# A change to a kernel

A Trainium2 kernel in raw Bass. Each change is traced through the code before it is run; then its result is given, and at the end why.

## The inputs

From the reference program:

~~~python
kernel_name = 'mk_prb_d1_jaxref_r8_5d4ddb'
_drawn_inputs = setup_inputs
def setup_inputs(seed: int=0):
    np.random.seed(seed)
    _w = jnp.asarray
    def _L0_attn_setup():
        import jax, jax.numpy as jnp
        import numpy as np
        B, S, D = (2, 256, 128)
        H, DH = (16, 64)
        SCALE = DH ** (-0.5)
        key = jax.random.key(seed)
        ks = jax.random.split(key, 5)
        def w(k, shape):
            return jax.random.normal(k, shape, dtype=jnp.float32) * 0.02
        return {'x': jax.random.normal(ks[0], (B, S, D), dtype=jnp.float32), 'Wq': w(ks[1], (D, H * DH)), 'Wk': w(ks[2], (D, H * DH)), 'Wv': w(ks[3], (D, H * DH)), 'Wo': w(ks[4], (H * DH, D)), 'bo': jnp.zeros((D,), dtype=jnp.float32)}
    _L0_attn_in = _L0_attn_setup()
    def _L0_ffn_setup():
        import jax, jax.numpy as jnp
        import numpy as np
        B, T, D, E = (4, 128, 128, 8)
        HD = 4 * D
        key = jax.random.key(seed)
        k1, k2, k3, k4 = jax.random.split(key, 4)
        std = 0.5 * D ** (-0.5)
        bound = 3.0 ** 0.5 * std
        x = jax.random.normal(k1, (B, T, D), dtype=jnp.float32)
        router_w = jax.random.normal(k2, (E, D), dtype=jnp.float32) * 0.02
        expert_fc = jax.random.uniform(k3, (E, D, HD), dtype=jnp.float32, minval=-bound, maxval=bound)
        expert_proj = jax.random.normal(k4, (E, D, HD), dtype=jnp.float32) * 0.02
        return {'x': x, 'router_w': router_w, 'expert_fc': expert_fc, 'expert_proj': expert_proj}
    _L0_ffn_in = _L0_ffn_setup()
    _d = {'L0_attn_x': _L0_attn_in['x'], 'L0_attn_Wq': _L0_attn_in['Wq'], 'L0_attn_Wk': _L0_attn_in['Wk'], 'L0_attn_Wv': _L0_attn_in['Wv'], 'L0_attn_Wo': _L0_attn_in['Wo'], 'L0_attn_bo': _L0_attn_in['bo'], 'L0_ffn_router_w': _L0_ffn_in['router_w'], 'L0_ffn_expert_fc': _L0_ffn_in['expert_fc'], 'L0_ffn_expert_proj': _L0_ffn_in['expert_proj']}
    _x0 = _d['L0_attn_x']
    _d['L0_attn_x'] = jax.random.normal(jax.random.fold_in(jax.random.key(seed), 1), (1, 2048, 128), dtype=_x0.dtype)
    del _x0
    return _d
def setup_inputs(seed=0):
    import zlib
    import numpy as np
    out = dict(_drawn_inputs(seed))
    spreads = {'L0_attn_bo': (0.0, 0.316)}
    factors = {'L0_attn_Wq': 8.0, 'L0_attn_Wk': 8.0, 'L0_attn_Wv': 8.0, 'L0_attn_Wo': 8.0}
    for name, (base, spread) in spreads.items():
        noise = np.random.default_rng([zlib.crc32(name.encode()), seed]).standard_normal(out[name].shape)
        drawn = base * np.exp(spread * noise) if base else spread * noise
        out[name] = jnp.asarray(drawn.astype(out[name].dtype))
    for name, factor in factors.items():
        out[name] = (out[name] * factor).astype(out[name].dtype)
    return out
~~~

## The kernel

This version passes the check below. Parts that the changes do not touch are left out, as marked.

~~~python
from contextlib import ExitStack
import numpy as np
import concourse.bass as bass
from concourse import mybir
F32 = mybir.dt.float32
F32R = mybir.dt.float32r
U32 = mybir.dt.uint32
I32 = mybir.dt.int32
ALU = mybir.AluOpType
ACT = mybir.ActivationFunctionType
AX = mybir.AxisListType
S, D, H, DH = 2048, 128, 16, 64
E, HD = 8, 512
P = 128
NT = S // P
QB = 512
JB = S // QB
TB = QB // P
PAIRS = H // 2
NB = PAIRS * JB
NC = HD // P
SCALE = DH ** -0.5
EPS = 1e-5
class Lin:
    def __init__(self, off, coef=0, i=None):
        self.off, self.coef, self.i = off, (coef if i is not None else 0), i
    def __add__(self, k):
        return Lin(self.off + k, self.coef, self.i)
    def __sub__(self, k):
        return self + (-k)
    def __floordiv__(self, k):
        assert self.coef % k == 0
        return Lin(self.off // k, self.coef // k, self.i)
    def __mod__(self, k):
        assert self.coef % k == 0
        return self.off % k
    def place(self, a, r=0):
        v = a * self.off + r
        return v if self.i is None else self.i * (a * self.coef) + v
    def times(self, a, r=0):
        assert self.i is None or a * self.off + r >= 1
        return self.place(a, r)
def wait(eng, sem, value):
    if isinstance(value, int) and value <= 0:
        return
    eng.wait_ge(sem, value)
def address(eng, value):
# ... lines 48 to 65 stand in the diff
        def sb(name, shape, dt=F32):
            return ctx.enter_context(nc.sbuf_tensor(name, shape, dt))
        def sem(name):
            return ctx.enter_context(nc.semaphore(name))
        def bank(name, n=1):
            return ctx.enter_context(nc.psum_tensor(name, [P, n * QB], F32))
        Y = sb("Y", [P, NT, D])
        xT, xhi, xlo = sb("xT", [P, S]), sb("xhi", [P, S], F32R), sb("xlo", [P, S], F32R)
        ident, ones = sb("ident", [P, P]), sb("ones", [P, P])
        own = [slice(0, DH), slice(DH, P)]
# ... lines 76 to 84 stand in the diff
        wo_s = [sb(f"wo{k}", [P, D]) for k in range(2)]
        EX = [[sb(f"ex{h}{k}", [P, QB]) for k in range(SLOTS)] for h in range(2)]
        acc = [[sb(f"acc{h}{k}", [P, QB]) for k in range(2)] for h in range(2)]
        xn = V[1]
        back = xT[:, :].rearrange("p (t d) -> p t d", d=D)
        halves, mean_var = sb("halves", [P, NT, 6]), sb("mean_var", [P, NT, 2])
        std, rstd = sb("std", [P, NT]), sb("rstd", [P, NT])
        bob, eps = sb("bob", [P, D]), sb("eps", [P, 1])
        rw = sb("rw", [P, E])
        top, slot = sb("top", [P, NT]), sb("slot", [P, NT], U32)
        tiles_of, end, first_tile = (sb(n_, [P, E]) for n_ in ("tiles_of", "end", "first_tile"))
        owner, owner_i = sb("owner", [P, TILES]), sb("owner_i", [P, TILES], I32)
# ... lines 97 to 109 left out
        on = osb
        mx, nm = sb("mx", [P, 2, UNITS]), sb("nm", [P, 2, 2 * TB])
        mrow = sb("mrow", [2 * TB, P], F32R)
        MB_all, SB_all = bank("MB", 3), bank("SB", 3)
        MB, SB = ([a[:, k * QB:(k + 1) * QB] for k in range(3)] for a in (MB_all, SB_all))
        OB, XB = bank("OB"), bank("XB")
        t_s, t_m, t_pv, t_q, t_k, t_v, t_den, t_wo, t_nm = (
            sem(f"t_{n}") for n in ("s", "m", "pv", "q", "k", "v", "den", "wo", "nm"))
        a_e, a_o, a_q, a_k, a_w, a_v, a_nm, a_den = (
            [sem("a_e0"), sem("a_e1")], *(sem(f"a_{n}") for n in ("o", "q", "k", "w", "v", "nm", "den")))
        v_m, v_nm, v_q, v_k, v_w, v_rd, v_y = (
            sem(f"v_{n}") for n in ("m", "nm", "q", "k", "w", "rd", "y"))
        sums = [[sem(f"sum{h}_{k}") for k in range(2)] for h in range(2)]
        g_on, g_k0, a_k0, d_one = sem("g_on"), sem("g_k0"), sem("a_k0"), sem("d_one")
        d_x, d_c = [sem(f"d_x{j}") for j in range(JB)], sem("d_c")
        v_half, v_mv, a_std, v_rs, v_xn, t_x, a_x, g_lo, g_y, g_i, g_z = (sem(n_) for n_ in (
            "v_half", "v_mv", "a_std", "v_rs", "v_xn", "t_x", "a_x", "g_lo", "g_y", "g_i", "g_z"))
        a_q0 = sem("a_q0")
        t_lg, t_rk, v_r, v_mask, v_slot, v_own, d_sort = (
            sem(n_) for n_ in ("t_lg", "t_rk", "v_r", "v_mask", "v_slot", "v_own", "d_sort"))
# ... lines 130 to 136 stand in the diff
        v_y0 = sem("v_y0")
        d_out = sem("d_out")
        QD, KD = 6 * 16, 6 * 16
        def unit(n, kt, h):
            g = UNITS + 2 * kt + h + LEAD
            return n + g // UNITS, g % UNITS
        def units(n, kt, h):
            g = 2 * kt + h
            if n.off == 0 and g < 2 * (LEAD - MIDDLE):
                return [(n + 1, MIDDLE + 2 * g), (n + 1, MIDDLE + 2 * g + 1)] if g < LEAD - MIDDLE else \
# ... lines 147 to 175 stand in the diff
            for n in range(1, NB):
                block(Lin(n))
            last()
# ... lines 179 to 195 stand in the diff
            return a.unsqueeze(2).to_broadcast([P, a.shape[1], n])
        def under(a, n):
            return a.unsqueeze(1).to_broadcast([P, n, a.shape[1]])
        def has_tile(n):
            return TILE0 <= n.off < TILE0 + TILES
        with nc.Block() as block:
            @block.sync
            def _(sp):
# ... lines 204 to 208 left out
                def load_wo(pair):
                    rows = bass.ds(address(sp, pair.place(P)), P)
                    if pair.i is not None or pair.off:
                        wait(sp, t_wo, pair.times(JB, 1 - JB))
                    sp.dma_start(wo_s[pair % 2][:, :], wo[rows, :]).then_inc(d_wo[pair % 2], 16)
# ... lines 214 to 232 stand in the diff
                    for h in range(2):
                        copy(K1[0][h][other[h], q], K1[0][h][own[h], q], d_k0[c])
# ... lines 235 to 245 stand in the diff
                    e = sp.value_load(owner_i[0:1, bass.ds(r.place(1), 1)], min_val=0, max_val=E - 1)
                    sp.dma_start(tok[:, :], sorted_x[bass.ds(r.place(P), P), :]).then_inc(d_tile, 16)
                    sp.dma_start(w1[:, :], fc[bass.ds(e, 1), :, :].rearrange("e d h -> d (e h)")).then_inc(d_tile, 16)
                    sp.dma_start(w2[:, :, :], projT[bass.ds(e, 1), :, :].rearrange("e (c p) d -> p (e c) d", p=P))\
                      .then_inc(d_tile, 16)
                def store_tile(r):
                    wait(sp, a_res, r.times(1, 1))
                    sp.dma_start(sorted_y[bass.ds(r.place(P), P), :], res[:, :]).then_inc(d_res, 16)
                def first():
# ... lines 255 to 257 left out
                    load_w(Lin(0))
# ... lines 259 to 263 left out
                    load_w(Lin(1))
                    load_wo(Lin(0))
                    sp.wait_ge(d_q0, 32)
                    sp.wait_ge(a_q0, 1)
                    sp.sem_inc(d_q[0], QD)
                    for c in range(JB):
                        sp.wait_ge(d_k0[c], 32)
                    sp.wait_ge(g_k0, 2 * JB)
# ... lines 272 to 278 stand in the diff
                    sp.dma_start(sorted_x.rearrange("(r p) d -> p r d", p=P), under(res[:, :], TILES)).then_inc(d_res, 16)
                    place_max(Lin(0))
                def one(n):
                    pair = n // JB
                    if n % JB == 1:
                        if before(n, NB - 2 * JB):
                            load_w(pair + 2)
# ... lines 286 to 295 stand in the diff
                    if spread[1]:
# ... lines 297 to 308 stand in the diff
                        sp.wait_ge(v_y, NB - JB + j + 1)
                        sp.wait_ge(v_back, j + 1)
                        sp.dma_start(chunk(ov, j), chunk(Y, j)).then_inc(d_out, 16)
                    for q in range(TB):
                        k = NT - TB + q
                        sp.wait_ge(v_y, NB + q)
# ... lines 315 to 318 left out
            def _(pool):
                def add(n, kt, h):
                    a, done = acc[h][n % 2], sums[h][n % 2]
                    wait(pool, a_e[h], n.times(NT, kt + 1))
                    if kt == 1:
                        src = EX[h][0]
                    else:
                        wait(pool, done, added(n, kt - 1))
                        src = a
                    pool.tensor_tensor(a[:, :], src[:, :], EX[h][ex_slot(kt)][:, :], ALU.add).then_inc(done, 1)
# ... lines 329 to 337 left out
                def low_x(j):
                    q = slice(j * QB, (j + 1) * QB)
                    pool.wait_ge(a_x, j + 1)
                    pool.tensor_tensor(xlo[:, q], xT[:, q], xhi[:, q], ALU.subtract).then_inc(g_lo, 1)
                def low_k0(c):
                    q = slice(c * QB, (c + 1) * QB)
                    pool.wait_ge(a_k, c + 1)
                    for h in range(2):
                        pool.tensor_tensor(K2[0][h][own[h], q], EX[0][c][own[h], :], K1[0][h][own[h], q], ALU.subtract)                            .then_inc(g_k0, 1)
# ... lines 347 to 351 left out
                def fetch_results(ks):
                    pool.wait_ge(d_res, 16 * (TILES + 1))
                    pool.wait_ge(t_v, NB)
                    for k in ks:
                        pool.indirect_dma_start(back[:, k, :], None, sorted_y, indexed(k)).then_inc(d_back, 16)
                def first():
# ... lines 358 to 370 left out
                    for a, n, step, base in ((falling, E, -1, E), (tokens_in, NT, P, 0), (tile_no, TILES, 1, 0)):
                        ins = pool.iota(a[:, :], [[step, n]], base=base, channel_multiplier=0,
                                        allow_small_or_imprecise_dtypes=True)
                    ins.then_inc(g_i, 1)
                    pool.wait_ge(g_i, 6)
                    k_zeros, q_zeros = ([t[h][other[h], :] for t in ts for h in range(2)] for ts in (K2, Q2))
                    def zero(z):
                        pool.memset(z.bitcast(F32), 0.0).then_inc(g_z, 1)
                    for z in k_zeros[:2] + q_zeros[:2]:
                        zero(z)
                    pool.wait_ge(g_z, 4)
# ... lines 382 to 385 left out
                    pool.wait_ge(g_z, 6)
# ... lines 387 to 391 left out
                    for c in range(JB):
                        low_k0(c)
# ... lines 394 to 400 stand in the diff
                        pool.tensor_tensor(chunk(Y, j), chunk(Y, j), under(bob[:, :], TB), ALU.add).then_inc(g_y, 1)
                def one(n):
                    for kt in range(1, NT):
                        if kt == AT_ON and not (n.i is None and n.off == 0):
                            normalise(n - 1)
                        if kt == AT_UP + 1 and has_tile(n):
                            square(n - TILE0)
                        if on_pool(n, kt):
                            add(n, kt, 0)
                        add(n, kt, 1)
                        if (n.off, kt) in SORT:
                            sort_tokens((SORT.index((n.off, kt)),))
                        if (n.off, kt) in FETCH:
                            fetch_results((FETCH.index((n.off, kt)),))
                schedule(pool, first, one, lambda: None)
            @block.scalar
            def _(act):
                def exps(n, kt):
                    for h in range(2):
                        wait(act, t_s, n.times(2 * NT, 2 * kt + h + 1))
                        old = slot_before(n, kt)
# ... lines 422 to 428 stand in the diff
                    wait(act, t_q, pair.times(JB, -JB))
                    act.activation(whi[k][:, :, :], wraw[k][:, 0:2, :], ACT.Copy).then_inc(a_w, 1)
                def high_q(m):
                    wait(act, t_q, m.times(1, 1))
# ... lines 433 to 448 stand in the diff
                            wait(act, d_sort, 16 * NT)
                        wait(act, t_pv, pair.times(NT * JB, 1 - NT * JB))
                        act.activation(V[pair % 2][:, c * TB:(c + 1) * TB, :].rearrange("p t d -> p (t d)"), XB[:, :],
                                       ACT.Copy).then_inc(a_v, 1)
                def max_rows(m):
# ... lines 454 to 460 stand in the diff
                    wait(act, t_pv, n.times(NT, NT))
                    act.activation(osb[:, :], OB[:, :], ACT.Copy).then_inc(a_o, 1)
                def take_sums(n):
                    wait(act, t_den, n.times(1, 1))
                    act.activation(rd[:, :], XB[:, :], ACT.Copy).then_inc(a_den, 1)
                def root(j):
                    c = slice(j * TB, (j + 1) * TB)
# ... lines 468 to 470 left out
                def turned(j):
                    q = slice(j * QB, (j + 1) * QB)
                    act.wait_ge(t_x, j + 1)
                    act.activation(xhi[:, q], TX[j][:, :], ACT.Copy)
                    act.activation(xT[:, q], TX[j][:, :], ACT.Copy).then_inc(a_x, 1)
                def high_k0(c):
                    act.wait_ge(t_k, c + 1)
                    for h in range(2):
                        ins = act.activation(K1[0][h][own[h], c * QB:(c + 1) * QB], START[c][own[h], :], ACT.Copy)
                    ins.then_inc(a_k0, 1)
                    act.activation(EX[0][c][:, :], START[c][:, :], ACT.Copy).then_inc(a_k, 1)
                def high_q0():
                    act.wait_ge(t_q, 1)
                    for h in range(2):
                        ins = act.activation(Q1[0][h][own[h], :], START_Q[own[h], :], ACT.Copy, scale=SCALE)
                    ins.then_inc(a_q, 1)
                def copy_q0():
                    act.wait_ge(a_q, 1)
                    for h in range(2):
                        ins = act.activation(Q2[0][h][own[h], :], Q1[0][h][own[h], :], ACT.Copy)
                    ins.then_inc(a_q0, 1)
                def copy_tokens(r):
                    wait(act, t_tok, r.times(1, 1))
                    act.activation(tokT[:, :], XB[:, 0:P], ACT.Copy).then_inc(a_tok, 1)
                def rectify(r):
                    wait(act, t_up, r.times(1, 1))
                    act.activation(up[:, :], XB[:, :], ACT.Relu).then_inc(a_up, 1)
                def take_result(r):
                    wait(act, t_down, r.times(1, 1))
                    wait(act, d_res, r.times(16, 16))
                    act.activation(res[:, :], XB[:, 0:D], ACT.Copy).then_inc(a_res, 1)
                def first():
# ... lines 503 to 518 left out
                    for u in range(UNITS // 2):
                        if u == 5:
                            high_k0(3)
                        if u in BETWEEN:
                            kind, c = BETWEEN[u]
# ... lines 524 to 528 left out
                def one(n):
                    for kt in range(NT):
# ... lines 531 to 540 left out
                        if kt == 0 and n % JB == 0 and before(n, NB - JB):
                            split_w(n // JB + 1)
                        if kt == 0 and not (n.i is None and n.off == 0):
# ... lines 544 to 546 left out
                        if kt == AT_DEN and not (n.i is None and n.off == 0):
                            take_sums(n - 1)
                        if kt == AT_T and before(n, NB - 1):
                            max_rows(n + 1)
                schedule(act, first, one, lambda: take_o(Lin(NB - 1)))
            @block.vector
            def _(dve):
# ... lines 554 to 560 stand in the diff
                    dve.tensor_reduce(mx[:, 0, u:u + JB + 1:JB], PAIR[p % 2].rearrange("p (a k) -> p a k", a=2), AX.X,
                                      ALU.max).then_inc(v_m, 2)
                def minus_max(m):
                    wait(dve, v_m, m.times(UNITS, UNITS))
                    wait(dve, t_nm, m.times(1, -1))
                    dve.tensor_reduce(nm[:, m % 2, :], mx[:, m % 2, :].rearrange("p (a b) -> p a b", b=JB), AX.X,
                                      ALU.max, negate=True).then_inc(v_nm, 1)
                def add(n, kt):
                    a = acc[0][n % 2]
                    wait(dve, a_e[0], n.times(NT, kt + 1))
                    if kt == 1:
                        src = EX[0][0]
                    else:
                        wait(dve, sums[0][n % 2], added(n, kt - 1))
# ... lines 575 to 587 stand in the diff
                    dve.tensor_tensor(wlo[k][:, :, :], wraw[k][:, 0:2, :], whi[k][:, :, :], ALU.subtract).then_inc(v_w, 1)
                def statistics(j):
                    tiles = range(j * TB, (j + 1) * TB)
                    dve.wait_ge(d_x[j], 16)
                    for k in tiles:
                        ins = dve.bn_stats(halves[:, k, :], Y[:, k, :])
                    ins.then_inc(v_half, 1)
                    dve.wait_ge(v_half, j + 1)
                    for k in tiles:
                        ins = dve.bn_aggr(mean_var[:, k, :], halves[:, k, :])
                    ins.then_inc(v_mv, 1)
                def rows(j):
                    c = slice(j * TB, (j + 1) * TB)
# ... lines 601 to 603 left out
                    for k in range(j * TB, (j + 1) * TB):
                        ins = dve.tensor_scalar(xn[:, k, :], Y[:, k, :], mean_var[:, k, 0:1], rstd[:, k:k + 1],
                                                ALU.subtract, ALU.mult)
                    ins.then_inc(v_xn, 1)
# ... lines 608 to 614 stand in the diff
                def step(ins):
                    routed[0] += 1
                    ins.then_inc(v_r, 1)
                    dve.wait_ge(v_r, routed[0])
                def choose():
                    logit = XB[:, 0:NT * E].rearrange("p (t e) -> p e t", e=E)
# ... lines 621 to 623 left out
                    step(dve.tensor_reduce(top[:, :], by_tile, AX.X, ALU.max))
                    step(dve.tensor_tensor(pick[:, :, :], logit, under(top[:, :], E), ALU.is_equal))
                    step(dve.tensor_tensor(pick[:, :, :], pick[:, :, :], over(falling[:, :], NT), ALU.mult))
                    step(dve.tensor_reduce(top[:, :], pick[:, :, :].rearrange("p e t -> p t e"), AX.X, ALU.max))
                    dve.tensor_tensor(mask[:, :, :], pick[:, :, :], under(top[:, :], E), ALU.is_equal).then_inc(v_mask, 1)
                def rank(part):
                    if part == 0:
                        count_tokens()
                    elif part == 1:
                        first_tiles()
                    else:
                        find_slots()
# ... lines 636 to 646 left out
                def first_tiles():
# ... lines 648 to 652 left out
                    step(dve.scalar_tensor_tensor(out=place[:, :, :], in0=over(first_tile[:, :], NT), scalar=float(P),
                                                  in1=place[:, :, :], op0=ALU.mult, op1=ALU.add))
                def find_slots():
                    step(dve.tensor_tensor(place[:, :, :], place[:, :, :], mask[:, :, :], ALU.mult))
                    step(dve.tensor_reduce(top[:, :], place[:, :, :].rearrange("p e t -> p t e"), AX.X, ALU.add))
                    dve.tensor_copy(slot[:, :], top[:, :]).then_inc(v_slot, 1)
                def find_owners():
                    step(dve.tensor_tensor(past[:, :, :], over(tile_no[:, :], E), under(end[:, :], TILES), ALU.is_ge))
                    step(dve.tensor_reduce(owner[:, :], past[:, :, :], AX.X, ALU.add))
                    dve.tensor_scalar(owner_i[:, :], owner[:, :], float(E - 1), None, ALU.min).then_inc(v_own, 1)
                def take_back(j):
                    dve.wait_ge(d_back, 16 * NT)
                    dve.wait_ge(v_y, NB - 2)
# ... lines 666 to 676 stand in the diff
                    dve.reciprocal(rd[:, cols], rd[:, cols]).then_inc(v_rd, 1)
                def sum_up(n):
                    wait(dve, t_wo, n.times(1, 1))
                    if n.off == NB - 2:
                        dve.wait_ge(v_back, JB)
                    y = Y[:, (n % JB) * TB:(n % JB + 1) * TB, :].rearrange("p t d -> p (t d)")
                    dve.tensor_tensor(y, XB[:, :], y, ALU.add).then_inc(v_y, 1)
                def first():
# ... lines 685 to 687 left out
                    low_w(Lin(0))
# ... lines 689 to 694 left out
                    for p in range(UNITS // 2):
                        maxima_pair(p)
                        if p in BETWEEN:
                            kind, c = BETWEEN[p]
# ... lines 699 to 706 left out
                def one(n):
                    start = n.i is None and n.off == 0
                    for kt in range(NT):
# ... lines 710 to 712 left out
                        if kt == AT_NM and before(n, NB - 1):
                            minus_max(n + 1)
                        if kt in AT_KV and before(n, NB - JB):
                            kind, pair, c = kv_jobs(n)[AT_KV.index(kt)]
                            if kind == "k":
                                low_k(pair, c)
                        for m in q_jobs(n, kt):
# ... lines 720 to 740 stand in the diff
                            else:
                                sum_up(n - 1)
                def last():
                    def sum_head(q, h):
                        y = Y[:, NT - TB + q, :]
                        if h == 0:
                            dve.wait_ge(v_back, JB)
                            dve.wait_ge(t_wo, NB + q // 2)
                        else:
                            dve.wait_ge(v_y0, q + 1)
                        dve.scalar_tensor_tensor(out=y, in0=LAST[q // 2][h][:, q * P:(q + 1) * P], scalar=rd[:, 2 * q + h:2 * q + h + 1],
                                                 in1=y, op0=ALU.mult, op1=ALU.add).then_inc((v_y0, v_y)[h], 1)
                    dve.wait_ge(t_den, NB)
                    dve.reciprocal(rd[:, 0:2 * TB], XB[:, 0:2 * TB]).then_inc(v_rd, 1)
                    dve.wait_ge(v_rd, 2 * (NB - 1) + 1)
# ... lines 756 to 762 left out
            def _(pe):
# ... lines 764 to 781 left out
                def ranks():
# ... lines 783 to 787 left out
                    pe.matmul(XB[:, NT * E:2 * NT * E], ones[:, :], chosen, start=True, stop=True).then_inc(t_rk, 1)
                def turn_tokens(r):
                    take_spare(a_tok, r.times(1, 1))
                    wait(pe, d_tile, r.times(48, 48))
                    pe.transpose(XB[:, 0:P], tok[:, :], ident[:, :]).then_inc(t_tok, 1)
                def expert_up(r):
                    take_spare(a_up, r.times(1, 1))
                    wait(pe, a_tok, r.times(1, 1))
                    for c in range(NC):
                        mm = pe.matmul(XB[:, c * P:(c + 1) * P], w1[:, c * P:(c + 1) * P], tokT[:, :], start=True, stop=True)
                    mm.then_inc(t_up, 1)
                def expert_down(r):
                    take_spare(a_res, r.times(1, 1))
                    wait(pe, g_hid, r.times(1, 1))
                    for c in range(NC):
# ... lines 803 to 829 stand in the diff
                    for a in range(2):
                        u = ORDER[2 * p + a]
                        h, q, c = u // (TB * JB), u // JB % TB, u % JB
                        mm = pe.matmul(PAIR[p % 2][:, a * QB:(a + 1) * QB], Q1[0][h][:, q * P:(q + 1) * P],
                                       K1[0][h][:, c * QB:(c + 1) * QB], start=True, stop=True)
                    mm.then_inc(t_m, 2)
                def times_v(n, kt, tiles):
                    for h in range(2):
                        wait(pe, a_e[h], n.times(NT, kt + tiles))
                    if kt == 0:
                        wait(pe, a_o, n.times(1))
                        wait(pe, a_v, (n // JB).times(JB, JB))
                    for k in range(kt, kt + tiles):
                        for h in (0, 1) if (k - kt) % 2 == 0 else (1, 0):
                            mm = pe.matmul(OB[own[h], :], V[(n // JB) % 2][:, k, own[h]], EX[h][ex_slot(k)][:, :],
                                           start=(k == 0), stop=(k == NT - 1))
                    mm.then_inc(t_pv, tiles)
# ... lines 847 to 886 left out
                def turn_max(m):
                    if m.off == 0:
                        pe.wait_ge(a_k, JB)
# ... lines 890 to 894 left out
                    pe.transpose(bank[0:2 * TB, 0:P], nm[:, m % 2, :], ident[:, :]).then_inc(t_nm, 1)
                def first():
                    pe.wait_ge(g_i, 4)
                    def first_k(c):
# ... lines 899 to 901 left out
                        if c == 3:
                            pe.wait_ge(a_k, 1)
# ... lines 904 to 914 left out
                    pe.wait_ge(d_q0, 32)
                    for p in range(UNITS // 2):
# ... lines 917 to 921 left out
                        if p in BETWEEN:
                            kind, c = BETWEEN[p]
# ... lines 924 to 934 left out
                def one(n):
                    start = n.i is None and n.off == 0
                    for kt in range(NT):
# ... lines 938 to 943 left out
                        if has_tile(n):
                            if kt == AT_TOK:
                                turn_tokens(n - TILE0)
                            if kt == AT_UP:
                                expert_up(n - TILE0)
                            if kt == AT_DOWN:
                                expert_down(n - TILE0)
                        if kt in AT_KV and before(n, NB - JB):
                            make_kv(*kv_jobs(n)[AT_KV.index(kt)])
                        for m in q_jobs(n, kt):
                            make_q(m)
                        if kt == AT_WO and not start:
                            project(n - 1)
                        if kt == AT_T and before(n, NB - 1):
# ... lines 958 to 970 stand in the diff
                    take_spare(v_rd, 2 * (NB - 1) + 1)
                    for h in range(2):
                        wait(pe, sums[h][n % 2], added(n, NT - 1))
                    for q in range(TB):
                        for h in range(2):
                            mm = pe.matmul(XB[:, 2 * q + h:2 * q + h + 1], acc[h][n % 2][:, q * P:(q + 1) * P], ones[:, 0:1],
                                           start=True, stop=True)
                    mm.then_inc(t_den, 1)
                    pe.wait_ge(a_o, NB)
                    pe.wait_ge(v_m, UNITS * NB)
# ... lines 981 to 987 left out
def kernel(L0_attn_x, L0_attn_Wq, L0_attn_Wk, L0_attn_Wv, L0_attn_Wo, L0_attn_bo, L0_ffn_router_w, L0_ffn_expert_fc,
# ... lines 989 to 992 left out
    ins = {
# ... lines 994 to 997 left out
    ins = {n: np.ascontiguousarray(a) for n, a in ins.items()}
# ... lines 999 to 1003 left out
~~~

## The check

Each version is built for the chip and then run in the instruction-level simulator with its race detector on. The run must end, and the outputs must be finite and agree with the reference within bounds. A version can fail by a data race, a semaphore race, a deadlock, NaN or inf, wrong values, a read of memory that it has not written, or a refusal by the build. The simulator fills memory that was never written with NaN and refuses most reads of bytes that still belong to an earlier tile.

## Change 1, to the kernel above

~~~diff
--- before.py
+++ after.py
@@ -48,18 +48,19 @@
     return value if isinstance(value, int) else eng.snap(value)
 LEAD = 8
 UNITS = 2 * TB * JB
-SLOTS = 6
-BATCH = 4
-AT_DEN, AT_KV, AT_Q, AT_WO, AT_NM, AT_T = 4, (1, 9), 7, 11, 11, 12
-AT_INV, AT_ON = (4, 8), 9
-AT_TOK, AT_UP, AT_DOWN = 2, 3, 6
+SLOTS = 9
+BATCH = 8
+QS = 3
+AT_DEN, AT_KV, AT_Q, AT_WO, AT_NM, AT_T = 8, (1, 9), 5, 13, 11, 12
+AT_INV, AT_ON = 8, 10
+AT_TOK, AT_UP, AT_DOWN = 2, 3, 10
 TILES = NT + E - 1
 TILE0 = 3
-AT_Q2, AT_RANK = 2, 3
-AT_PLACE, AT_OWN = (4, 8, 12), (1, 12)
-SORT = [(0, kt) for kt in range(13, NT)] + [(1, kt) for kt in range(1, 14)]
+AT_RANK = 7
+AT_PLACE, AT_OWN = 8, (1, 0)
+SORT = [(0, kt) for kt in range(10, NT)] + [(1, kt) for kt in range(1, 11)]
 FETCH = [(n, kt) for n in (NB - 4, NB - 3) for kt in (2, 4, 6, 8, 11, 14)] + [(NB - 2, kt) for kt in range(1, 8, 2)]
-BACK = (12, 13, 14, 15)
+BACK = {14: (0, 1), 15: (2, 3)}
 assert FETCH[0][0] >= TILE0 + TILES and len(SORT) == len(FETCH) == NT
 def layer(nc, x, wq, wk, wv, wo, bo, router_wT, fc, projT, out):
     with ExitStack() as ctx:
@@ -76,9 +77,9 @@
         other = [slice(DH, P), slice(0, DH)]
         maxrow = [slice(DH, DH + 1), slice(0, 1)]
         K1, K2 = ([[sb(f"{n}_{k}{h}", [P, S], F32R) for h in range(2)] for k in range(2)] for n in ("K1", "K2"))
-        Q1, Q2 = ([[sb(f"{n}_{k}{h}", [P, QB], F32R) for h in range(2)] for k in range(JB)] for n in ("Q1", "Q2"))
+        Q1, Q2 = ([[sb(f"{n}_{k}{h}", [P, QB], F32R) for h in range(2)] for k in range(QS)] for n in ("Q1", "Q2"))
         V = [sb(f"V{k}", [P, NT, P]) for k in range(2)]
-        qhi, qlo, khi, klo = (sb(n, [P, QB], F32R) for n in ("qhi", "qlo", "khi", "klo"))
+        high, low = (sb(n, [P, QB], F32R) for n in ("high", "low"))
         wraw = [sb(f"wraw{k}", [P, 3, P]) for k in range(2)]
         whi = [sb(f"whi{k}", [P, 2, P], F32R) for k in range(2)]
         wlo = [sb(f"wlo{k}", [P, 2, P], F32R) for k in range(2)]
@@ -130,7 +131,7 @@
         d_tile, t_tok, t_up, t_down, a_tok, a_up, a_res, g_hid, d_res, d_back, v_back = (
             sem(n_) for n_ in ("d_tile", "t_tok", "t_up", "t_down", "a_tok", "a_up", "a_res", "g_hid", "d_res",
                                "d_back", "v_back"))
-        d_q, d_nm = ([sem(f"d_{n}{k}") for k in range(JB)] for n in ("q", "nm"))
+        d_q, d_nm = ([sem(f"d_{n}{k}") for k in range(QS)] for n in ("q", "nm"))
         d_k, d_w, d_wo = ([sem(f"d_{n}{k}") for k in range(2)] for n in ("k", "w", "wo"))
         d_k0 = [sem(f"d_k0{c}") for c in range(JB)]
         d_q0 = sem("d_q0_")
@@ -147,29 +148,48 @@
                     [(n + 1, LEAD + g)]
             m, u = unit(n, kt, h)
             return [(m, u)] if before(m, NB) else []
-        def in_ring(i):
-            return i if i < 2 else (i + 1) % 3
+        def bank_of(n, i):
+            return (UNITS * n.off + i) % 3
         def ring_before(n, i):
-            return (n - 1, {0: 29, 1: 30, 4: 31}[i]) if i in (0, 1, 4) else (n, i - (2 if i < 4 else 3))
+            return (n, i - 3) if i >= 3 else (n - 1, i - 3 + UNITS)
+        def on_dve(n):
+            k = n.off
+            if k == NB - 1:
+                return {t: [t] for t in range(1, NT)}
+            if k == NB - 2:
+                return {8: [5, 6], 12: [9, 10, 11, 12], 13: [13], 14: [14], NT: [15]}
+            if k == 0:
+                return {NT: [12, 13, 14, 15]}
+            if k == 1:
+                return {8: [4, 5, 6], NT: [12, 13, 14, 15]}
+            return {8: [5, 6], NT: [12, 13, 14, 15] if k >= FETCH[0][0] else [13, 14, 15]}
         def on_pool(n, kt):
-            if n.off == NB - 1 or (n.off == NB - 2 and kt >= 9):
-                return False
-            return kt % BATCH == 1 or (kt % BATCH == 2 and n.off != 1)
+            return all(kt not in tiles for tiles in on_dve(n).values())
         def ex_slot(kt):
-            return SLOTS - 1 if kt == NT - 1 else kt % (SLOTS - 1)
+            return SLOTS - 1 if kt == BATCH else kt % BATCH
         def slot_before(n, kt):
-            if kt == NT - 1:
+            if kt % BATCH == 0:
                 return n - 1, kt
-            return (n, kt - SLOTS + 1) if kt >= SLOTS - 1 else (n - 1, kt + NT - SLOTS)
+            return (n, kt - BATCH) if kt > BATCH else (n - 1, kt + BATCH)
+        def batches(n, kt):
+            if n.off == NB - 1:
+                now = {4: [(n, 0, 4)], 8: [(n, 4, 4)], 12: [(n, 8, 4)], NT - 1: [(n, 12, 3)]}
+            else:
+                now = {8: [(n, 0, 8)]}
+            if n.off == NB - 2:
+                now[12] = [(n, 8, 4)]
+            if n.off == NB - 1:
+                now[0] = [(n - 1, 12, 4)]
+            elif n.off:
+                now[0] = [(n - 1, 8, 8)]
+            return now.get(kt, [])
         def added(n, kt):
             return (n // 2).times(NT - 1, max(kt, 1))
         def kv_jobs(n):
             j = n % JB
             return [("k" if j < 2 else "v", n // JB + 1, 2 * (j % 2) + c) for c in range(2)]
         def q_jobs(n, kt):
-            if n.i is None and n.off == 0:
-                return [Lin(2)] * (kt == AT_Q2) + [Lin(3)] * (kt == AT_WO)
-            return [n + 3] * (kt == AT_Q and before(n, NB - 3))
+            return [n + 2] * (kt == AT_Q and before(n, NB - 2))
         def schedule(eng, first, block, last):
             first()
             block(Lin(0))
@@ -179,17 +199,30 @@
         def before(n, limit):
             return n.i is not None or n.off < limit
         def q_ready(eng, m):
-            wait(eng, d_q[m % JB], (m // JB).times(QD, QD))
+            wait(eng, d_q[m % QS], (m // QS).times(QD, QD))
         BETWEEN = {0: ("v", 0), 2: ("v", 1), 4: ("v", 2), 6: ("v", 3), 8: ("q", 1),
                    9: ("r", 0), 11: ("r", 1), 13: ("r", 2), 15: ("r", 3)}
         TX = [MB[0], MB[1], SB[0], SB[1]]
         START_Q, START = MB[2], [OB, SB[2], MB[2], OB]
         PAIR = [a[:, 0:2 * QB] for a in (MB_all, SB_all)]
-        EARLY, MIDDLE = 2, 5
+        EARLY, MIDDLE = 3, 5
         ORDER = [r * JB + c for c in range(JB) for r in range(2 * TB)]
         LAST = [SB[0:2], MB[0:2]]
         def k_ready(eng, pair):
             wait(eng, d_k[pair % 2], (pair // 2).times(JB * KD, JB * KD))
+        def staging_free(eng, n, job):
+            k_blocks = n.off < NB - JB
+            j, k = n.off % JB, (n.off // JB + 1) % 2
+            chunks = n.off // JB // 2 * JB
+            if k_blocks and (job, j) in (("q", 0), ("q", 1), ("a", 1), ("q", 2)):
+                done = {("q", 0): 1, ("a", 1): 2, ("q", 1): 3, ("q", 2): 4}[job, j]
+                if k == 0:
+                    chunks += JB
+                wait(eng, d_k[k], (chunks + done) * KD)
+            elif job == "b":
+                q_ready(eng, n + 2)
+            else:
+                q_ready(eng, n + 1)
         def chunk(a, j):
             return a[:, j * TB:(j + 1) * TB, :]
         def over(a, n):
@@ -214,19 +247,19 @@
                 def copy(dst, src, s):
                     sp.dma_start(dst.bitcast(F32), src.bitcast(F32)).then_inc(s, 16)
                 def spread_q(m):
-                    k = m % JB
+                    k = m % QS
                     wait(sp, v_q, m.times(1, 1))
                     for h in range(2):
-                        copy(Q1[k][h][own[h], :], qhi[own[h], :], d_q[k])
-                        copy(Q2[k][h][own[h], :], qhi[own[h], :], d_q[k])
-                        copy(Q1[k][h][other[h], :], qlo[own[h], :], d_q[k])
+                        copy(Q1[k][h][own[h], :], high[own[h], :], d_q[k])
+                        copy(Q2[k][h][own[h], :], high[own[h], :], d_q[k])
+                        copy(Q1[k][h][other[h], :], low[own[h], :], d_q[k])
                 def spread_k(pair, c):
                     k, q = pair % 2, slice(c * QB, (c + 1) * QB)
                     wait(sp, v_k, pair.times(JB, c + 1 - JB))
                     for h in range(2):
-                        copy(K1[k][h][own[h], q], khi[own[h], :], d_k[k])
-                        copy(K1[k][h][other[h], q], khi[own[h], :], d_k[k])
-                        copy(K2[k][h][own[h], q], klo[own[h], :], d_k[k])
+                        copy(K1[k][h][own[h], q], high[own[h], :], d_k[k])
+                        copy(K1[k][h][other[h], q], high[own[h], :], d_k[k])
+                        copy(K2[k][h][own[h], q], low[own[h], :], d_k[k])
                 def spread_k0(c):
                     q = slice(c * QB, (c + 1) * QB)
                     sp.wait_ge(a_k0, c + 1)
@@ -235,11 +268,11 @@
                 def spread_q0():
                     sp.wait_ge(v_q, 1)
                     for h in range(2):
-                        copy(Q1[0][h][other[h], :], qlo[own[h], :], d_q0)
+                        copy(Q1[0][h][other[h], :], low[own[h], :], d_q0)
                 def place_max(m):
-                    k = m % JB
+                    k = m % QS
                     wait(sp, a_nm, m.times(1, 1))
-                    wait(sp, g_z, 4 + 2 * JB)
+                    wait(sp, g_z, 4 + 2 * QS)
                     for h in range(2):
                         copy(Q2[k][h][maxrow[h], :], mrow[h * TB:(h + 1) * TB, :], d_nm[k])
                 def load_tile(r):
@@ -272,7 +305,7 @@
                     sp.sem_inc(d_k[0], JB * KD)
                     spread_q(Lin(1))
                     sp.wait_ge(g_i, 5)
-                    sp.wait_ge(g_z, 4 + 2 * JB)
+                    sp.wait_ge(g_z, 4 + 2 * QS)
                     for h in range(2):
                         for k in range(2):
                             sp.dma_start(K2[k][h][maxrow[h], :].bitcast(F32), ones[0:NT, :]).then_inc(d_one, 16)
@@ -286,10 +319,6 @@
                     spread = kv_jobs(n) if before(n, NB - JB) and n % JB < 2 else [None, None]
                     if spread[0]:
                         spread_k(*spread[0][1:])
-                    if has_tile(n):
-                        store_tile(n - TILE0)
-                    if has_tile(n + 1) and n.off >= TILE0:
-                        load_tile(n + 1 - TILE0)
                     for kt in range(NT):
                         for m in q_jobs(n, kt):
                             spread_q(m)
@@ -297,12 +326,15 @@
                         spread_k(*spread[1][1:])
                     if n % JB == 1 and before(n, NB - JB):
                         load_wo(pair + 1)
+                    if has_tile(n):
+                        store_tile(n - TILE0)
+                    if before(n, NB - 1):
+                        place_max(n + 1)
                     if n.off == TILE0 - 1:
                         sp.wait_ge(d_sort, 16 * NT)
                         sp.wait_ge(v_own, 1)
-                        load_tile(Lin(0))
-                    if before(n, NB - 1):
-                        place_max(n + 1)
+                    if has_tile(n + 1):
+                        load_tile(n + 1 - TILE0)
                 def last():
                     ov = out.rearrange("o (t p) d -> p (o t) d", p=P)
                     for j in range(JB - 1):
@@ -394,7 +426,7 @@
                     pool.wait_ge(g_k0, 2 * JB)
                     for z in q_zeros[4:] + k_zeros[2:]:
                         zero(z)
-                    pool.wait_ge(g_z, 4 + 2 * JB)
+                    pool.wait_ge(g_z, 4 + 2 * QS)
                     pool.wait_ge(d_c, 32)
                     for j in range(JB):
                         pool.wait_ge(v_xn, j + 1)
@@ -422,7 +454,7 @@
                         if old[0].i is not None or old[0].off >= 0:
                             wait(act, t_pv, old[0].times(NT, old[1] + 1))
                             wait(act, sums[h][old[0] % 2], added(*old))
-                        act.activation(EX[h][ex_slot(kt)][:, :], SB[in_ring(2 * kt + h)][:, :], ACT.Exp).then_inc(a_e[h], 1)
+                        act.activation(EX[h][ex_slot(kt)][:, :], SB[bank_of(n, 2 * kt + h)][:, :], ACT.Exp).then_inc(a_e[h], 1)
                 def split_w(pair):
                     k = pair % 2
                     wait(act, d_w[k], (pair // 2).times(48, 48))
@@ -433,16 +465,13 @@
                     if m.off == 1:
                         act.wait_ge(d_q0, 32)
                     else:
-                        q_ready(act, m - 1)
-                    act.activation(qhi[:, :], XB[:, :], ACT.Copy, scale=SCALE).then_inc(a_q, 1)
+                        staging_free(act, m - 2, "q")
+                    act.activation(high[:, :], XB[:, :], ACT.Copy, scale=SCALE).then_inc(a_q, 1)
                 def kv(kind, pair, c):
                     if kind == "k":
                         wait(act, t_k, pair.times(JB, c + 1))
-                        if c:
-                            wait(act, d_k[pair % 2], (pair // 2).times(JB * KD, c * KD))
-                        else:
-                            k_ready(act, pair - 1)
-                        act.activation(khi[:, :], XB[:, :], ACT.Copy).then_inc(a_k, 1)
+                        staging_free(act, Lin((pair - 1).times(JB, c // 2)), "ab"[c % 2])
+                        act.activation(high[:, :], XB[:, :], ACT.Copy).then_inc(a_k, 1)
                     else:
                         wait(act, t_v, pair.times(JB, c + 1))
                         if pair.off == 1:
@@ -454,7 +483,7 @@
                     wait(act, t_nm, m.times(1, 1))
                     if not (m.i is None and m.off == 0):
                         old = m - 1
-                        wait(act, d_nm[old % JB], (old // JB).times(32, 32))
+                        wait(act, d_nm[old % QS], (old // QS).times(32, 32))
                     nm_bank = OB if m.off == 0 else XB
                     act.activation(mrow[:, :], nm_bank[0:2 * TB, 0:P], ACT.Copy).then_inc(a_nm, 1)
                 def take_o(n):
@@ -554,7 +583,7 @@
                 def maxima(m, i, u=None):
                     u = i if u is None else u
                     wait(dve, t_m, m.times(UNITS, i + 1))
-                    dve.tensor_reduce(mx[:, m % 2, u:u + 1], MB[in_ring(i)][:, :], AX.X, ALU.max).then_inc(v_m, 1)
+                    dve.tensor_reduce(mx[:, m % 2, u:u + 1], MB[bank_of(m, i)][:, :], AX.X, ALU.max).then_inc(v_m, 1)
                 def maxima_pair(p):
                     u = ORDER[2 * p]
                     dve.wait_ge(t_m, 2 * p + 2)
@@ -575,13 +604,8 @@
                         src = a
                     dve.tensor_tensor(a[:, :], src[:, :], EX[0][ex_slot(kt)][:, :], ALU.add).then_inc(sums[0][n % 2], 1)
                 def add_own(n, kt):
-                    for t in range(max(kt - BATCH + 1, 1), kt + 1):
-                        if not on_pool(n, t):
-                            add(n, t)
-                    if kt == 0 and before(n - 1, NB) and not (n.i is None and n.off == 0):
-                        for t in range(NT - BATCH + 1, NT):
-                            if not on_pool(n - 1, t):
-                                add(n - 1, t)
+                    for t in on_dve(n).get(kt, []):
+                        add(n, t)
                 def low_w(pair):
                     k = pair % 2
                     wait(dve, a_w, pair.times(1, 1))
@@ -608,7 +632,7 @@
                 def low_q0():
                     dve.wait_ge(a_q, 1)
                     for h in range(2):
-                        ins = dve.scalar_tensor_tensor(out=qlo[own[h], :], in0=START_Q[own[h], :], scalar=SCALE,
+                        ins = dve.scalar_tensor_tensor(out=low[own[h], :], in0=START_Q[own[h], :], scalar=SCALE,
                                                        in1=Q1[0][h][own[h], :], op0=ALU.mult, op1=ALU.subtract)
                     ins.then_inc(v_q, 1)
                 routed = [0]
@@ -666,11 +690,11 @@
                     dve.tensor_tensor(chunk(Y, j), chunk(Y, j), chunk(back, j), ALU.add).then_inc(v_back, 1)
                 def low_q(m):
                     wait(dve, a_q, m.times(1, 1))
-                    dve.scalar_tensor_tensor(out=qlo[:, :], in0=XB[:, :], scalar=SCALE, in1=qhi[:, :],
+                    dve.scalar_tensor_tensor(out=low[:, :], in0=XB[:, :], scalar=SCALE, in1=high[:, :],
                                              op0=ALU.mult, op1=ALU.subtract).then_inc(v_q, 1)
                 def low_k(pair, c):
                     wait(dve, a_k, pair.times(JB, c + 1))
-                    dve.tensor_tensor(klo[:, :], XB[:, :], khi[:, :], ALU.subtract).then_inc(v_k, 1)
+                    dve.tensor_tensor(low[:, :], XB[:, :], high[:, :], ALU.subtract).then_inc(v_k, 1)
                 def invert(n, part):
                     cols = slice(part * QB // 2, (part + 1) * QB // 2)
                     wait(dve, a_den, n.times(1, 1))
@@ -720,21 +744,20 @@
                             low_q(m)
                         if kt == 0 and n % JB == 0 and before(n, NB - JB):
                             low_w(n // JB + 1)
-                        if n.off == NB - 1:
-                            if kt == 0:
-                                add_own(n, kt)
-                            else:
-                                add(n, kt)
-                        elif kt % BATCH == 0:
-                            add_own(n, kt)
-                        if kt in AT_INV and not start:
-                            invert(n - 1, AT_INV.index(kt))
-                        if start and kt in AT_PLACE:
-                            rank(AT_PLACE.index(kt))
+                        if kt == 0 and not start:
+                            add_own(n - 1, NT)
+                        add_own(n, kt)
+                        if kt == AT_INV and not start:
+                            invert(n - 1, 0)
+                            invert(n - 1, 1)
+                        if start and kt == AT_PLACE:
+                            for part in range(3):
+                                rank(part)
                         if (n.off, kt) == AT_OWN:
                             find_owners()
-                        if n.off == NB - 2 and kt in BACK:
-                            take_back(BACK.index(kt))
+                        if n.off == NB - 2:
+                            for j in BACK.get(kt, ()):
+                                take_back(j)
                         if kt == AT_WO:
                             if start:
                                 dve.wait_ge(g_y, JB)
@@ -803,27 +826,33 @@
                         mm = pe.matmul(XB[:, 0:D], hid[:, c * P:(c + 1) * P], w2[:, c, :], start=(c == 0), stop=(c == NC - 1))
                     mm.then_inc(t_down, 1)
                 def scores(n, kt, h):
-                    par, k, keys = (n // JB) % 2, n % JB, slice(kt * P, (kt + 1) * P)
-                    tile = SB[in_ring(2 * kt + h)]
+                    par, k, keys = (n // JB) % 2, n % QS, slice(kt * P, (kt + 1) * P)
+                    tile = SB[bank_of(n, 2 * kt + h)]
                     m, i = ring_before(n, 2 * kt + h)
-                    wait(pe, a_e[i % 2], m.times(NT, i // 2 + 1))
+                    if m.off >= 0:
+                        wait(pe, a_e[i % 2], m.times(NT, i // 2 + 1))
                     if kt == 0 and h == 0:
                         q_ready(pe, n)
                     pe.matmul(tile[:, :], K1[par][h][:, keys], Q1[k][h][:, :], start=True, stop=False)
                     if kt == 0 and h == 0:
-                        wait(pe, d_nm[k], (n // JB).times(32, 32))
+                        wait(pe, d_nm[k], (n // QS).times(32, 32))
                         wait(pe, d_one, 64)
                     pe.matmul(tile[:, :], K2[par][h][:, keys], Q2[k][h][:, :], start=False, stop=True).then_inc(t_s, 1)
                 def max_unit(m, i, u=None):
                     u = i if u is None else u
                     h, q, c = u // (TB * JB), u // JB % TB, u % JB
-                    par, k = (m // JB) % 2, m % JB
+                    par, k = (m // JB) % 2, m % QS
                     m0, i0 = ring_before(m, i)
-                    wait(pe, v_m, m0.times(UNITS, i0 + 1))
+                    if m.off > 1 or i >= 3:
+                        wait(pe, v_m, m0.times(UNITS, i0 + 1))
+                    elif i == 0:
+                        pe.wait_ge(a_k, 3)
+                    else:
+                        pe.wait_ge(v_m, UNITS - 2)
                     if i == 0 and (m.i is not None or m.off):
                         q_ready(pe, m)
                         k_ready(pe, m // JB)
-                    pe.matmul(MB[in_ring(i)][:, :], Q1[k][h][:, q * P:(q + 1) * P],
+                    pe.matmul(MB[bank_of(m, i)][:, :], Q1[k][h][:, q * P:(q + 1) * P],
                               K1[par][h][:, c * QB:(c + 1) * QB], start=True, stop=True).then_inc(t_m, 1)
                 def max_pair(p):
                     wait(pe, v_m, 2 * p - 2)
@@ -958,13 +987,8 @@
                             turn_max(n + 1)
                         if kt == AT_DEN and not start:
                             denominators(n - 1)
-                        if kt % BATCH == 0:
-                            if kt:
-                                times_v(n, kt - BATCH, BATCH)
-                            elif not start:
-                                times_v(n - 1, NT - BATCH, BATCH)
-                        if kt == NT - 1 and n.i is None and n.off == NB - 1:
-                            times_v(n, NT - BATCH, BATCH - 1)
+                        for m, tile, tiles in batches(n, kt):
+                            times_v(m, tile, tiles)
                 def last():
                     times_v(Lin(NB - 1), NT - 1, 1)
                     n = Lin(NB - 1)
~~~

### Trace

1. The diff, in order.
- Constants: SLOTS 9, BATCH 8, QS 3; new AT_* points; SORT, BACK.
- Q1/Q2 drop to three slots; qhi, qlo, khi, klo become `high`, `low`; d_q, d_nm are sized by QS.
- `in_ring` becomes `bank_of`; `ring_before`, `on_dve`, `ex_slot`, `slot_before`, `batches` and `q_jobs` (now n+2) are new or changed.
- `q_ready` goes modulo QS; EARLY is 3; `staging_free` is new.
- SP: copies read high/low, g_z counts use QS, and store and load move to the block end.
- ACT: exps bank and staging waits. DVE: bank, adds, inversions, ranks, BACK. PE: banks, start-up waits in `max_unit`, batches.

2. Space. A [P, QB] fp32 tile takes 2 KiB per partition. EX gains 3x2 tiles (+12 KiB), Q1/Q2 lose four (-8), staging loses two (-4). The net is 0.

3. Zero count. q_zeros has 2*QS = 6 entries and k_zeros has 4. The four first zeros, the g_z 6 step, then `q_zeros[4:] + k_zeros[2:]` (four) give 10 = 4 + 2*QS. Q2[2] is covered.

4. Score and max banks. `(UNITS*n.off + i) % 3`, with UNITS 32. For i = 0 the predecessor is (n-1, 29), index 32n-3, the same bank. For i >= 3 it is i-3. Scores wait a_e of exactly that unit; for n = 0 the predecessor is negative and the wait is dropped, where the old value was 16*(-1)+16 = 0 or so and was skipped as well. Does SB[2], now unit 2 of block 0, still hold START[1]? turn_max(0) waits a_k 4, and the d_nm wait needs that transpose first, so its reader is done.

5. Max units of m = 1. bank_of(1,0) = 2, (1,1) = 0, (1,2) = 1. MB[2] last held START[2], read by high_k0(2), whose third a_k is waited. MB[0:2] last held pair 14, and v_m reaches 30 with it: UNITS-2 fits. Unit 3 waits v_m 33. units(0,...) for g = 0,1,2 gives 5..10, then 11, 12, 13: continuous. The calls using EARLY are left out.

6. EX slots. kt 0..7 use slots 0..7, kt 8 uses slot 8, kt 9..15 use slots 1..7. slot_before(n,0) = (n-1,0), (n,8) -> (n-1,8), (n,3) -> (n-1,11), (n,9) -> (n,1). All match. Each exp waits t_pv and the sums of that old tile; added(n,0) is 1, the add that reads tile 0.

7. Does exps(n,9) deadlock? It needs t_pv 16n+2. Batch (n,0,8) sits at PE kt 8 and waits a_e 16n+8, which exps 0..7 give. Denominators(n-1) precede it and need the sums of n-1, finished by DVE at kt 0 of block n. exps(n,1) needs t_pv 16(n-1)+10, from the batch at PE kt 0. No cycle.

8. Batch coverage. n = 0: (0,0,8) at 8, (0,8,8) in block 1 at 0. n = 30: 0..7 at 8, 8..11 at 12, 12..15 in block 31 at 0. n = 31: 4, 4, 4, 3 and the last 1. Each totals 16. OB's first tile waits a_o n, and the halves are in different quadrants, whose zero regions the Trainium skill (PSUM page) keeps independent.

9. Adds. on_dve(5) is {8:[5,6], 16:[13,14,15]}; Pool takes the rest of 1..15. Pool add 7 waits DVE at kt 8, whose add 5 waits Pool's 4. For n = 30, Pool holds 1-4, 7, 8 and DVE 5, 6, 9-15. For n = 31 DVE has all of head 0's. Each add after tile 1's waits for the previous count, so the two incrementers alternate in order. Accumulator reuse in n+2 follows denominators(n) on PE through scores and a_e.

10. Q slots. q(n+2) is made at kt 5 of block n and lands in the slot of n-1. Its writers wait v_q <- a_q <- t_q, and the TensorE page says matmuls complete in program order, so all scores(n-1) are over. First use is max_unit(n+2,0) at kt 12, with q_ready. In block 0, q(2) feeds units of block 2 at kt 12. d_q[0] gets QD by sem_inc for q(0), then QD for q(3): (3//3)*QD+QD = 192. d_nm is 32 per turn and agrees.

11. Staging, blocks 0..4. Users of `high` run a, q, b. Block 0 a waits q(1); q waits d_k[1] 96 (chunk 0); b waits q(2). Block 1 a waits 192 (chunk 1); q waits 288; b waits q(3). Block 2 q waits 384. Block 3 q(5) waits q(4). Block 4 a waits q(5), then d_k[0] with 4 earlier chunks + 1. Block 8: k = 1, chunks = 4, as pair 1 left. Block 12: k = 0, chunks = 4+4 = 8, pairs 0 and 2. Block 28 waits q(29), the previous user. At every wait the next chunk cannot be in flight, so each total is a full count; the DMA page asks for this. `low` is written after a_q or a_k, thus after the same wait, and DVE's read of `high` precedes the spread.

12. SP order. In block 1 load_wo(1) waits t_wo 1, reached by project(0) at kt 13. Does anything earlier need SP? spread_q and spread_k come before; place_max(2) is needed first by scores(2). store_tile needs a_res from kt 10, and load_tile feeds the next block's kt 2. No printed cycle.

13. Routing. Ranks at PE kt 7, DVE reads at kt 8, XB is next used at kt 9. Sort starts at Pool (0,10) after v_slot from kt 8; 6 + 10 = 16 calls. Sort ends at (1,10), before V[1] is written in block 2 behind d_sort. find_owners at (1,0) follows the ranks and precedes SP's v_own wait.

14. Normalisation and output. Sums kt 8, two inversions (v_rd still two per block), normalise at 10, project at 13. take_back at 14 waits v_y 30, which sum_up(29) gives at kt 13 of block 30; sum_up(30) waits v_back 4 afterwards. FETCH has 12 + 4 = 16 calls, done by kt 7.

15. Weights. q(4p+3) is now made in block 4p+1; split_w(p+2) in block 4p+4 waits t_q 4p+4, which covers it. V reuse waits t_pv 64p+1, after the last batch of the older pair.

16. Weighing. The riskiest new access is ACT overwriting `high` while DMAs may still read it; `staging_free` closes it with the chunk totals in step 11. Start-up calls and XB release lines that are left out remain a residual doubt. Nothing printed fails, so a pass is forecast.

Verdict before the run: it passes the check (chance of passing: 80 in 100).

### Result

The version passed the check. It also gave the right result on a Trainium2 chip.

## Why change 1 passed

A near version failed with a data race:

~~~text
RaceCondition: Single-core race (core 0)
WRITE(high) without proper synchronization with prior op READ(high) that updates d_k1 to 128, but this WRITE only waited on d_k1 >= 96. The prior op is SDMA packets on HWDGE queue of SP (qSPDynamicHW) engines 0,1,2,3,4,5,6,7,8,9,10,11,12,13,14,15 (#49 on engine 0).
Prior Instruction I-123 :  SP DMACopy out=[dt.float32@K1_10_set+131584:[[2048, 64], [1, 512]]] in=[dt.float32@high_set:[[512, 64], [1, 512]]] queue=qSPDynamicHW mode=Copy oob_is_err=True cce_op=AluOpType.bypass single_packet=False ant_dge_precooked=False  update:S[d_k1]+=16
[cut]
~~~

From that version to this one (the hunks that bear on the fault; 2 others are left out):

~~~diff
--- before.py
+++ after.py
@@ -211,13 +211,17 @@
         def k_ready(eng, pair):
             wait(eng, d_k[pair % 2], (pair // 2).times(JB * KD, JB * KD))
-        def staging_free(eng, n, kind, c=0):
-            k_job = n % JB < 2 and before(n, NB - JB)
-            if kind == "q" and k_job:
-                pair, c = n // JB + 1, 2 * (n % JB)
-                wait(eng, d_k[pair % 2], (pair // 2).times(JB * KD, (c + 1) * KD))
-            elif kind == "q" or c % 2 == 0:
+        def staging_free(eng, n, job):
+            k_blocks = n.off < NB - JB
+            j, k = n.off % JB, (n.off // JB + 1) % 2
+            chunks = n.off // JB // 2 * JB
+            if k_blocks and (job, j) in (("q", 0), ("q", 1), ("a", 1), ("q", 2)):
+                done = {("q", 0): 1, ("a", 1): 2, ("q", 1): 3, ("q", 2): 4}[job, j]
+                if k == 0:
+                    chunks += JB
+                wait(eng, d_k[k], (chunks + done) * KD)
+            elif job == "b":
+                q_ready(eng, n + 2)
+            else:
                 q_ready(eng, n + 1)
-            else:
-                q_ready(eng, n + 2)
         def chunk(a, j):
             return a[:, j * TB:(j + 1) * TB, :]
@@ -467,5 +471,5 @@
                     if kind == "k":
                         wait(act, t_k, pair.times(JB, c + 1))
-                        staging_free(act, Lin((pair - 1).times(JB, c // 2)), "k", c)
+                        staging_free(act, Lin((pair - 1).times(JB, c // 2)), "ab"[c % 2])
                         act.activation(high[:, :], XB[:, :], ACT.Copy).then_inc(a_k, 1)
                     else:
~~~

The easiest place to break is `high`, now shared by q blocks and k chunks. In block 1 the first job, `kv` for pair 1 chunk 2, overwrites `high`, whose last DMA readers are chunk 1's copies. `staging_free` maps `("a", 1)` to 2 chunks, so ScalarE waits `d_k[1]` >= 2*96 = 192. `("q", 2)` maps to 4, or 384, for the q job after chunk 3.

The near version gave chunk 2 only `q_ready(eng, n + 1)`, which is q(2), the user before chunk 1. The message fits: 128 = 96 + 2*16 is chunk 1's second copy, reading `high` into `K1_10`, while the strongest `d_k1` wait so far was 96, from the q job of block 0. The write is likely chunk 2's `high` activation; the cut message does not name it. The near version also lacked the chunk 3 wait before q(4); that pair was not reported.

The deciding rule is that a staging buffer may be rewritten by a compute engine only once the DMAs that last read it are known complete, here by their full completion count. It comes from the message, and the Trainium skill's DMA page agrees that only the full count means all engines finished. Each value is a full count, since SP issues the next chunk's copies only after `v_k`, which follows this write.

The trace in hindsight. The forecast was right. Step 11 decided it: it walked the users of `high` in order a, q, b and matched each wait to the previous user, including "Block 1 a waits 192 (chunk 1)" and "Block 2 q waits 384". These are exactly the two waits that the near version lacked. Steps 5 and 13 rested partly on left-out lines: the calls that use EARLY, and the places where ranks and the other XB users are called. The pass settles those doubts for this input, in the simulator and in the chip's result.

To carry over. When separate DMA staging buffers are merged into one, list all its users in issue order across block edges, and check that each overwrite follows a wait for the full DMA count of the user immediately before it.
